# A change to a kernel

A Trainium2 kernel in raw Bass. Each change is traced through the code before it is run; then its result is given, and at the end why.

## The inputs

From the reference program:

~~~python
kernel_name = 'mk_prb_d1_jaxref_r8_0e9f28'
_drawn_inputs = setup_inputs
def setup_inputs(seed: int=0):
    np.random.seed(seed)
    _w = jnp.asarray
    def _L0_attn_setup():
        import jax, jax.numpy as jnp
        import numpy as np
        N_EMBD = 128
        N_HEAD = 16
        HEAD_DIM = N_EMBD // N_HEAD
        LATENT_DIM = N_EMBD // 2
        B, T = (4, 256)
        key = jax.random.key(seed)
        ks = jax.random.split(key, 5)
        def init(k, fan_in, fan_out):
            bound = 1.0 / np.sqrt(fan_in)
            return jax.random.uniform(k, (fan_in, fan_out), jnp.float32, -bound, bound)
        return {'x': jax.random.normal(ks[0], (B, T, N_EMBD), jnp.float32), 'Wc_down': init(ks[1], N_EMBD, LATENT_DIM), 'Wq_up': init(ks[2], LATENT_DIM, N_EMBD), 'Wkv_up': init(ks[3], LATENT_DIM, 2 * HEAD_DIM), 'Wc_proj': init(ks[4], N_EMBD, N_EMBD)}
    _L0_attn_in = _L0_attn_setup()
    def _L0_ffn_setup():
        import jax, jax.numpy as jnp
        import numpy as np
        B, S, D = (2, 256, 128)
        E, K, DFF = (8, 2, 4 * 128)
        EPS_GATE = 1e-08
        EPS_LN = 1e-05
        key = jax.random.key(seed)
        ks = jax.random.split(key, 4)
        scaled = lambda k, shape, fan: jax.random.normal(k, shape, jnp.float32) / np.sqrt(fan).astype(np.float32)
        return {'x': jax.random.normal(ks[0], (B, S, D), jnp.float32), 'Wg': scaled(ks[1], (D, E), D), 'bg': jnp.zeros((E,), jnp.float32), 'W1': scaled(ks[2], (E, D, DFF), D), 'b1': jnp.zeros((E, DFF), jnp.float32), 'W2': scaled(ks[3], (E, DFF, D), DFF), 'b2': jnp.zeros((E, D), jnp.float32), 'gamma': jnp.ones((D,), jnp.float32), 'beta': jnp.zeros((D,), jnp.float32)}
    _L0_ffn_in = _L0_ffn_setup()
    _d = {'L0_attn_x': _L0_attn_in['x'], 'L0_attn_Wc_down': _L0_attn_in['Wc_down'], 'L0_attn_Wq_up': _L0_attn_in['Wq_up'], 'L0_attn_Wkv_up': _L0_attn_in['Wkv_up'], 'L0_attn_Wc_proj': _L0_attn_in['Wc_proj'], 'L0_ffn_Wg': _L0_ffn_in['Wg'], 'L0_ffn_bg': _L0_ffn_in['bg'], 'L0_ffn_W1': _L0_ffn_in['W1'], 'L0_ffn_b1': _L0_ffn_in['b1'], 'L0_ffn_W2': _L0_ffn_in['W2'], 'L0_ffn_b2': _L0_ffn_in['b2'], 'L0_ffn_gamma': _L0_ffn_in['gamma'], 'L0_ffn_beta': _L0_ffn_in['beta']}
    _x0 = _d['L0_attn_x']
    _d['L0_attn_x'] = jax.random.normal(jax.random.fold_in(jax.random.key(seed), 1), (16, 512, 128), dtype=_x0.dtype)
    del _x0
    return _d
def setup_inputs(seed=0):
    import zlib
    import numpy as np
    out = dict(_drawn_inputs(seed))
    spreads = {'L0_ffn_bg': (0.0, 0.435),
     'L0_ffn_b1': (0.0, 0.8),
     'L0_ffn_b2': (0.0, 0.605),
     'L0_ffn_gamma': (1.0, 0.6),
     'L0_ffn_beta': (0.0, 0.8)}
    factors = {'L0_attn_Wc_down': 3.915,
     'L0_attn_Wq_up': 8.0,
     'L0_attn_Wkv_up': 3.992,
     'L0_attn_Wc_proj': 3.981}
    for name, (base, spread) in spreads.items():
        noise = np.random.default_rng([zlib.crc32(name.encode()), seed]).standard_normal(out[name].shape)
        drawn = base * np.exp(spread * noise) if base else spread * noise
        out[name] = jnp.asarray(drawn.astype(out[name].dtype))
    for name, factor in factors.items():
        out[name] = (out[name] * factor).astype(out[name].dtype)
    return out
~~~

## The kernel

This version passes the check below. Parts that the changes do not touch are left out, as marked.

~~~python
from contextlib import ExitStack
import concourse.bass as bass
from concourse import mybir
F32 = mybir.dt.float32
F32R = mybir.dt.float32r
BF16 = mybir.dt.bfloat16
ALU = mybir.AluOpType
ACT = mybir.ActivationFunctionType
AX_X = mybir.AxisListType.X
P = 128
D = 128
NB = 16
T = 512
TT = T // P
NT = NB * TT
H = 16
DH = D // H
LAT = 64
G = 4
NJ = H // G
NSTEP = NB * NJ
E = 8
F = 512
FC = F // P
NC = E * FC
SCALE = 1.0 / float(DH) ** 0.5
EPS_LN = 1e-5
EPS_GATE = 1e-8
C_ID = 0
C_CAUSAL = C_ID + P
C_CAUSALT = C_CAUSAL + P
C_NEGQ = C_CAUSALT + P
C_NEGK = C_NEGQ + 1
C_ONEK = C_NEGK + 1
C_HALF = C_ONEK + 1
C_MONE = C_HALF + TT
C_LESS = C_MONE + TT
C_END = C_LESS + E * E
R_MAX = 3 * DH
MX_UNITS = ((0, 0, 4), (1, 0, 2), (1, 2, 2)) + tuple((i, g, 1) for i in (2, 3) for g in range(G))
EX_UNITS = tuple((i, g, 1) for i in (0, 1) for g in range(G)) + ((2, 0, 2), (2, 2, 2), (3, 0, 4))
NU = len(MX_UNITS)
assert len(EX_UNITS) == NU
RING = 3
EX_DONE = tuple(1 + max(w for w in range(NU) if EX_UNITS[w][0] == i) for i in range(TT))
def bank_freed(w):
    before = [v - NU for v in range(NU) if v % RING == w % RING] + [v for v in range(w) if v % RING == w % RING]
    return before[-1] + 1
ROUTER_OPS = 21
KEY_DMAS = 16 * G
ROW_DMAS = 16 * 2 * TT
RING_H = 8
LW2 = 3
C_TURN = 8
C_STATS = C_TURN + 1
C_NORM = C_STATS + 3
def build(nc, x, wcd, wqu, wkvu, wcp, wg, bg, w1, b1, w2, b2, gamma, beta, const, selc, resid, out):
    with ExitStack() as ctx:
        def sb(name, shape, dt=F32, scope=ctx):
            return scope.enter_context(nc.sbuf_tensor(name, shape, dt))
        def sem(name):
            return ctx.enter_context(nc.semaphore(name))
# ... lines 63 to 82 left out
        A = lambda name, shape, dt=F32: sb(name, shape, dt, scope_a)
# ... lines 84 to 130 left out
        B = lambda name, shape, dt=F32: sb(name, shape, dt, scope_b)
# ... lines 132 to 150 left out
        ps = ctx.enter_context(nc.psum_tensor("ps", [P, 8, T], F32))
        PS_MX, PS_EX, PS_PV, PS_MISC = 0, RING, 2 * RING, 2 * RING + 1
# ... lines 153 to 176 left out
        def seq_rows(view, b):
            return view[b, :, :, :] if isinstance(b, int) else \
                view[bass.ds(b, 1), :, :, :].rearrange("a p i d -> p (a i) d")
        def stage(it, u, lag, n_all, unroll, per=1):
            assert (u - lag) % per == 0
            n = it * (unroll // per) + (u - lag) // per
            if isinstance(it, int) and not 0 <= n < n_all:
                return None
            return n
        def trips(eng, body, head=1):
            for it in range(head):
                body(it)
            with eng.Fori(head, NB // 2 - 1) as it:
                body(it)
            body(NB // 2 - 1)
        def loops(eng, body, lags, n_steps, unroll, head=1):
            total = -(-(n_steps + max(lags)) // unroll)
            full = n_steps // unroll
            for it in range(head):
                body(it)
            with eng.Fori(head, full) as it:
                body(it)
            for it in range(full, total):
                body(it)
        block = ctx.enter_context(nc.Block())
        LAGA = dict(x=0, st=1, xT=2, kv=3, v=4, q=4, lg=5, mx=5, m=6, w=6, ex=7, rt=8, pv3=8, pvT=8, yT=13, c=14)
        SEQ = ("x", "st", "xT", "kv", "v", "lg", "w", "rt", "yT", "c")
        XSLOT = {LAGA[w] % 4: w for w in ("kv", "v", "yT", "c")}
        X2SLOT = {LAGA[w] % 4: w for w in ("xT", "lg")}
        def a_idx(it, u, what):
            per = 4 if what in SEQ else 1
            if (u - LAGA[what]) % per:
                return None
            return stage(it, u, LAGA[what], NB if per == 4 else NSTEP, 8, per)
        def a_par(u, what):
            per = 4 if what in SEQ else 1
            return (u - LAGA[what]) // per
        def plain(eng):
            eng.sem_inc(s_passed, 1)
        def pair(b, it, u, what):
            return b // 2 if isinstance(b, int) else it + a_par(u, what) // 2
# ... lines 218 to 247 left out
            def load_w(k):
                e = k // 2
                if k >= 2:
                    sp.wait_ge(s["wl"], k - 1)
                if k % 2 == 0:
                    sp.dma_start(wraw[:, 0, :], w1[e, :, :]).then_inc(ld["w1"], 16)
                else:
                    sp.dma_start(wraw[:, 1, :].rearrange("p (c d) -> p c d", c=FC),
                                 w2[e, :, :].rearrange("(c p) d -> p c d", p=P)).then_inc(ld["w2"], 16)
            def rows(par):
                return xin[:, par, :].rearrange("p (i d) -> p i d", i=TT)
# ... lines 259 to 276 left out
                                             ms[r * G * TT + i:(r + 1) * G * TT:TT, a_par(u, "m") % 2, :].bitcast(F32))\
                                    .then_inc(s_mrow[r4], 16)
                    b = a_idx(it, u, "kv")
                    if b is not None:
                        par = a_par(u, "kv") % 2
                        sp.wait_ge(s["kf"], b + 1)
                        if not (isinstance(b, int) and b < 2):
                            sp.wait_ge(s["ex_ps"], (4 * b - 4) * NU)
                        else:
                            sp.wait_ge(s["kone"], 1)
                        for g in range(G):
                            r = slice(32 * g, 32 * g + R_MAX)
                            sp.dma_start(kpad[r, par, g, :].bitcast(F32), kf[r, :].bitcast(F32))\
                                .then_inc(s_kpad[par], 16)
                    b = a_idx(it, u, "yT")
                    if b is not None:
                        par = a_par(u, "yT") % 2
                        if not (isinstance(b, int) and b < 2):
                            sp.wait_ge(s_xr[par], pair(b, it, u, "yT") * 16)
                        sp.dma_start(rows(par), seq_rows(x_v, b)).then_inc(s_xa[par], 16)
                    b = a_idx(it, u, "c")
                    if b is not None:
                        par = a_par(u, "c") % 2
                        sp.wait_ge(s["xo"], b + 1)
                        sp.dma_start(seq_rows(resid_v, b), rows(par)).then_inc(s_xr[par], 16)
            loops(sp, body, LAGA.values(), NSTEP, 8, head=3)
            sp.dma_start(gam[:, :], gamma.rearrange("(a d) -> a d", a=1).to_broadcast([P, D])).then_inc(ld["gam"], 16)
            sp.dma_start(bet[:, :], beta.rearrange("(a d) -> a d", a=1).to_broadcast([P, D])).then_inc(ld["bet"], 16)
            for par in range(2):
                sp.wait_ge(s_xr[par], 16 * (NB // 2))
            sp.wait_ge(s["xo"], NB)
            sp.wait_ge(s["cz"], 1)
            sp.dma_start(selcw[0:2 * E, :], selc).then_inc(ld["sel"], 16)
            def body_b(it):
                for par in range(2):
                    b = it * 2 + par
                    if not (isinstance(b, int) and b < 2):
                        sp.wait_ge(s["fo"], b - 1)
                    sp.dma_start(rows(par), seq_rows(resid_v, b)).then_inc(s_xb[par], 16)
                    if not (isinstance(b, int) and b == 0):
                        store(b - 1, (par + 1) % 2)
            def store(b, par):
                sp.wait_ge(s["fo"], b + 1)
                sp.dma_start(seq_rows(out_v, b), fo[:, par, :].rearrange("p (i d) -> p i d", i=TT))\
                    .then_inc(s_out[par], 16)
            trips(sp, body_b)
            store(NB - 1, 1)
            for par in range(2):
                sp.wait_ge(s_out[par], 16 * (NB // 2))
        @block.tensor
        def _(pe):
            def mm3(o, ah, al, bh, bl, start=True, stop=True, skip=False):
                pe.matmul(o, ah, bh, start=start, stop=False, skip_group_check=skip)
                pe.matmul(o, ah, bl, start=False, stop=False, skip_group_check=skip)
                return pe.matmul(o, al, bh, start=False, stop=stop, skip_group_check=skip)
            pe.wait_ge(ld["cst"], 16)
            pe.wait_ge(ld["wcd"], 16)
            pe.transpose(ps[0:LAT, 0, 0:P], wcd_s[:, :], ident).then_inc(s["wcdT_ps"], 1)
            pe.wait_ge(s["wcdT"], 1)
            pe.wait_ge(ld["wqu"], 16)
            pe.wait_ge(ld["wkvu"], 16)
            pe.matmul(ps[:, 1, 0:D + 2 * DH], wcdT[:, :], wup[:, :], start=True, stop=True).then_inc(s["fold_ps"], 1)
            pe.wait_ge(ld["b1"], 16)
            pe.transpose(ps[:, 2, 0:NC], b1r[:, :], ident[0:NC, 0:NC]).then_inc(s["b1_ps"], 1)
            pe.wait_ge(s["wgl"], 1)
            pe.wait_ge(s["wstl"], 1)
            pe.wait_ge(s["const_b"], 2)
            pe.wait_ge(s["kone"], 1)
            pe.wait_ge(s["vone"], 1)
            pe.wait_ge(s["b1T"], 1)
            def misc_wait(it, u, slot):
                for sm, v in misc_freed(it, u, slot):
                    pe.wait_ge(sm, v)
            def body(it):
                for u in range(8):
                    n_mx, n_ex = a_idx(it, u, "mx"), a_idx(it, u, "ex")
                    first = isinstance(it, int) and it == 0
                    masks = []
                    def max_scores(w):
                        i, g0, gn = MX_UNITS[w]
                        cols = (i + 1) * P
                        r4, kb = a_par(u, "mx") % 4, (a_par(u, "mx") // 4) % 2
                        if w == 0:
                            pe.wait_ge(s["qs"], n_mx + 1)
                            if a_par(u, "mx") % 4 == 0:
                                pe.wait_ge(s_kpad[kb], ((n_mx // 8 if isinstance(n_mx, int) else it + a_par(u, "mx") // 8)
                                                        + 1) * KEY_DMAS)
                        if not (first and n_mx == 0 and w < RING):
                            pe.wait_ge(s["mx"], n_mx * NU + bank_freed(w))
                        heads = lambda a: a.rearrange("p (g c) -> p g c", g=gn)
                        o = heads(ps[:, PS_MX + w % RING, 0:gn * cols])
                        mm = pe.matmul(o, qs[:, r4, bass.ts(i, P)], kpad[:, kb, g0:g0 + gn, 0:cols], start=True,
                                       stop=(gn == 1), skip_group_check=True)
                        if gn == 1:
                            mm.then_inc(s["mx_ps"], 1)
                        else:
                            masks.append((o[:, :, i * P:cols], causal_b, "mx_ps"))
                    def exp_scores(w):
                        i, g0, gn = EX_UNITS[w]
                        cols = T - i * P
                        r4, kb = a_par(u, "ex") % 4, (a_par(u, "ex") // 4) % 2
                        if w == 0:
                            pe.wait_ge(s_mrow[r4], (n_ex // 4 + 1) * ROW_DMAS if isinstance(n_ex, int) else
                                       (it * 2 + a_par(u, "ex") // 4 + 1) * ROW_DMAS)
                        if not (first and n_ex == 0 and w < RING):
                            pe.wait_ge(s["ex"], n_ex * NU + bank_freed(w))
                        o = ps[:, PS_EX + w % RING, 0:gn * cols].rearrange("p (g c) -> p g c", g=gn)
                        for h in range(gn):
                            pe.matmul(o[:, h, :], kpad[:, kb, g0 + h, bass.ts(i, P)], qs[:, r4, i * P:T],
                                      start=(h == 0), stop=False, skip_group_check=True)
                        masks.append((o[:, :, 0:P], causal_t, "ex_ps"))
                    def units(*ws):
                        masks.clear()
                        for w in ws:
                            if n_mx is not None:
                                max_scores(w)
                            if n_ex is not None:
                                exp_scores(w)
                        for o, mask, done in masks:
                            mask = mask[:, :].rearrange("p (g c) -> p g c", g=1).to_broadcast([P, o.shape[1], P])
                            pe.matmul(o, ident_b[:, :], mask, start=False, stop=True, skip_group_check=True)\
                                .then_inc(s[done], 1)
                    def pv(i, what="ex"):
                        n = a_idx(it, u, what)
                        if n is None:
                            return
                        vb = (a_par(u, what) // 4) % 2
                        if i == 0 and not (isinstance(n, int) and n == 0):
                            pe.wait_ge(s["pvs"], n)
                        pe.wait_ge(s["ex"], n * NU + EX_DONE[i])
                        for g in range(G):
                            mm = pe.matmul(ps[32 * g:32 * g + 32, PS_PV, i * P:T], vv[:, vb, i, :],
                                           pp[:, i % 2, g, 0:T - i * P], start=(i == 0), stop=(i == TT - 1))
                        mm.then_inc(s["pv"], 1)
                    def q_proj():
                        n = a_idx(it, u, "q")
                        if n is None:
                            return
                        misc_wait(it, u, "q")
                        j, kb = a_par(u, "q") % 4, (a_par(u, "q") // 4) % 2
                        mm3(misc, wsth[:, j, :], wstl[:, j, :], xh[:, kb, :], xl[:, kb, :]).then_inc(s["q_ps"], 1)
                    def max_rows():
                        n = a_idx(it, u, "m")
                        if n is None:
                            return
                        misc_wait(it, u, "m")
                        pe.wait_ge(s["nm"], n + 1)
                        pe.transpose(misc[0:2 * G * TT, 0:P], nmhl[:, a_par(u, "m") % 2, :], ident)\
                            .then_inc(s["mT_ps"], 1)
                    def pv_turn():
                        n = a_idx(it, u, "pvT")
                        if n is None:
                            return
                        misc_wait(it, u, "pvT")
                        pe.wait_ge(s["pvs"], n + 1)
                        for i in range(TT):
                            t = pe.transpose(misc[:, bass.ts(i, P)], pvs[:, bass.ts(i, P)], ident)
                        t.then_inc(s["pvT_ps"], 1)
                    def extra(slot):
                        what = (XSLOT if slot == "x" else X2SLOT).get(u % 4)
                        n = None if what is None else a_idx(it, u, what)
                        if n is None:
                            return
                        misc_wait(it, u, slot)
                        par = a_par(u, what) % 2
                        if what == "kv":
                            pe.wait_ge(s["xl"], n + 1)
                            mm3(misc, wsth[:, NJ, :], wstl[:, NJ, :], xh[:, par, :], xl[:, par, :])\
                                .then_inc(s["kv_ps"], 1)
                        elif what == "v":
                            pe.wait_ge(s["kvs"], n + 1)
                            for i in range(TT):
                                t = pe.transpose(misc[:, bass.ts(i, P)], kvs[:, bass.ts(i, P)], ident)
                            t.then_inc(s["v_ps"], 1)
                        elif what == "xT":
                            pe.wait_ge(s["xn"], n + 1)
                            for i in range(TT):
                                t = pe.transpose(misc[:, bass.ts(i, P)], xn[:, par, bass.ts(i, P)], ident)
                            t.then_inc(s["xT_ps"], 1)
                        elif what == "lg":
                            for i in range(TT):
                                o = misc[:, i * 2 * E:(i + 1) * 2 * E]
                                pe.matmul(o, xh[:, par, bass.ts(i, P)], wghl[:, :], start=True, stop=False)
                                t = pe.matmul(o[:, 0:E], xl[:, par, bass.ts(i, P)], wghl[:, 0:E],
                                              start=False, stop=True)
                            t.then_inc(s["lg_ps"], 1)
                        elif what == "yT":
                            for i in range(TT):
                                t = pe.transpose(misc[:, bass.ts(i, P)], y[:, par, i, :], ident)
                            t.then_inc(s["yT_ps"], 1)
                        else:
                            pe.wait_ge(s["yT"], n + 1)
                            for i in range(TT):
                                t = pe.matmul(misc[:, bass.ts(i, P)], yT[:, bass.ts(i, P)], wcp_s[:, :],
                                              start=True, stop=True)
                            t.then_inc(s["c_ps"], 1)
                    units(0)
                    pv(3, "pv3")
                    units(1)
                    max_rows()
                    units(2)
                    units(3)
                    q_proj()
                    units(4)
                    units(5)
                    pv(0)
                    units(6)
                    pv_turn()
                    units(7)
                    units(8)
                    pv(1)
                    extra("x")
                    units(9)
                    units(10)
                    extra("x2")
                    pv(2)
            loops(pe, body, LAGA.values(), NSTEP, 8, head=2)
            pe.wait_ge(s["selr"], 1)
            pe.wait_ge(s["wl"], 2 * E)
            pe.wait_ge(s["b2l"], 1)
            def turn_out(b, par):
                pe.wait_ge(s["fadd"], (b + 1) * (E - 1))
                if not (isinstance(b, int) and b == 0):
                    pe.wait_ge(s["fz"], b)
                for i in range(TT):
                    o = misc[:, bass.ts(i, P)]
                    pe.matmul(o, cws[0:2 * E, par, bass.ts(i, P)], b2h[:, :], start=True, stop=False)
                    pe.matmul(o, cws[0:2 * E, par, bass.ts(i, P)], b2l[:, :], start=False, stop=False)
                    t = pe.matmul(o, facc[:, par, bass.ts(i, P)], ident, start=False, stop=True)
                t.then_inc(s["ft_ps"], 1)
            def second(b, c):
                e, k = c // FC, c % FC
                if k == 0 and not (isinstance(b, int) and b == 0 and e < 2):
                    pe.wait_ge(s["yw"], b * E + e - 1)
                pe.wait_ge(s["hl"], b * NC + c + 1)
                mm3(ps[:, 4 + e % 2, :], w2h[:, bass.ts(c, P)], w2l[:, bass.ts(c, P)],
                    hh[:, c % RING_H, :], hl[:, c % RING_H, :], start=(k == 0), stop=(k == FC - 1))\
                    .then_inc(s["y_ps"], 1)
            def body_b(it):
                for par in range(2):
                    b = it * 2 + par
                    first = isinstance(b, int) and b == 0
                    for c in range(NC):
                        if c == 0:
                            pe.wait_ge(s["zl"], b + 1)
                        if not (first and c < 4):
                            pe.wait_ge(s["hf"], b * NC + c - 3)
                        mm3(ps[:, c % 4, :], w1h[:, bass.ts(c, P)], w1l[:, bass.ts(c, P)],
                            zh[:, par, :], zl[:, par, :]).then_inc(s["h_ps"], 1)
                        if c == 1:
                            pe.wait_ge(s["cwst"], b + 1)
                            if not first:
                                pe.wait_ge(s["cwb"], b * E)
                            for i in range(TT):
                                t = pe.transpose(ps[0:2 * E, 6, bass.ts(i, P)], cwst[:, bass.ts(i, 2 * E)], ident)
                            t.then_inc(s["ct_ps"], 1)
                        if c % FC == FC - 1:
                            e = c // FC
                            if e == 0:
                                pe.wait_ge(s["cws"], b + 1)
                            else:
                                pe.wait_ge(s["cwb"], b * E + e)
                            pe.matmul(ps[:, 6, :], selr[:, bass.ts(e, P)], cws[:, par, :], start=True, stop=True)\
                                .then_inc(s["cb_ps"], 1)
                        if c == C_TURN and not first:
                            turn_out(b - 1, (par + 1) % 2)
                        if c >= LW2:
                            second(b, c - LW2)
                        elif not first:
                            second(b - 1, NC + c - LW2)
            trips(pe, body_b)
            for c in range(NC - LW2, NC):
                second(NB - 1, c)
            turn_out(NB - 1, 1)
        @block.scalar
        def _(act):
            def copy(o, i):
                return act.activation(o, i, ACT.Copy)
            act.wait_ge(ld["cst"], 16)
            copy(causal_b[:, :], cst[:, C_CAUSAL:C_CAUSAL + P])
            copy(causal_t[:, :], cst[:, C_CAUSALT:C_CAUSALT + P]).then_inc(s["const_b"], 1)
            copy(ident_b[:, :], ident).then_inc(s["const_b"], 1)
            act.wait_ge(s["wcdT_ps"], 1)
            copy(wcdT[:, :], ps[0:LAT, 0, 0:P]).then_inc(s["wcdT"], 1)
            act.wait_ge(s["fold_ps"], 1)
            copy(wfold[:, :], ps[:, 1, 0:D + 2 * DH]).then_inc(s["fold"], 1)
            act.wait_ge(s["b1_ps"], 1)
            copy(b1T[:, :], ps[:, 2, 0:NC]).then_inc(s["b1T"], 1)
            act.wait_ge(ld["wg"], 16)
            copy(wghl[:, 0:E], wg_s[:, :]).then_inc(s["wgh"], 1)
            act.wait_ge(ld["b2"], 32)
            copy(b2h[:, :], b2r[:, :]).then_inc(s["b2h"], 1)
            act.wait_ge(s["wst"], 1)
            copy(wsth[:, :, :], wst[:, :, :]).then_inc(s["wsth"], 1)
            def body(it):
                for u in range(8):
                    n_ex = a_idx(it, u, "ex")
                    def exp_unit(w):
                        if n_ex is None:
                            return
                        i, g0, gn = EX_UNITS[w]
                        cols = T - i * P
                        act.wait_ge(s["ex_ps"], n_ex * NU + w + 1)
                        if g0 == 0 and not (isinstance(n_ex, int) and n_ex == 0 and i < 2):
                            act.wait_ge(s["pv"], n_ex * TT + i - 1)
                        act.activation(pp[:, i % 2, g0:g0 + gn, 0:cols],
                                       ps[:, PS_EX + w % RING, 0:gn * cols].rearrange("p (g c) -> p g c", g=gn),
                                       ACT.Exp, scale=SCALE).then_inc(s["ex"], 1)
                    exp_unit(0)
                    n = a_idx(it, u, "pvT")
                    if n is not None:
                        act.wait_ge(s["pv"], (n + 1) * TT)
                        if not (isinstance(n, int) and n == 0):
                            act.wait_ge(s["pvT_ps"], n)
                        copy(pvs[:, :], ps[:, PS_PV, :]).then_inc(s["pvs"], 1)
                    exp_unit(1)
                    n = a_idx(it, u, "m")
                    if n is not None:
                        act.wait_ge(s["mT_ps"], n + 1)
                        if not (isinstance(n, int) and n < 2):
                            r4 = (a_par(u, "m") - 2) % 4
                            act.wait_ge(s_mrow[r4], ((n - 2) // 4 + 1) * ROW_DMAS if isinstance(n, int) else
                                        (it * 2 + (a_par(u, "m") - 2) // 4 + 1) * ROW_DMAS)
                        copy(ms[:, a_par(u, "m") % 2, :], misc[0:2 * G * TT, 0:P]).then_inc(s["mT"], 1)
                    exp_unit(2)
                    exp_unit(3)
                    n = a_idx(it, u, "q")
                    if n is not None:
                        act.wait_ge(s["q_ps"], n + 1)
                        if not (isinstance(n, int) and n < 2):
                            act.wait_ge(s["qs"], n - 1)
                        copy(qh[:, a_par(u, "q") % 2, :], misc).then_inc(s["qh"], 1)
                    for w in range(4, 9):
                        exp_unit(w)
                    what = XSLOT[u % 4]
                    n = a_idx(it, u, what)
                    if n is not None:
                        par = a_par(u, what) % 2
                        if what == "kv":
                            act.wait_ge(s["kv_ps"], n + 1)
                            if not (isinstance(n, int) and n == 0):
                                act.wait_ge(s["kf"], n)
                                act.wait_ge(s["v_ps"], n)
                            copy(kh[:, :], misc).then_inc(s["kh"], 1)
                            copy(kvs[:, :], misc).then_inc(s["kvs"], 1)
                        elif what == "v":
                            act.wait_ge(s["v_ps"], n + 1)
                            if not (isinstance(n, int) and n < 2):
                                act.wait_ge(s["pv"], (4 * n - 4) * TT)
                            copy(vv[:, par, :, 0:DH], misc.rearrange("p (i c) -> p i c", i=TT)
                                 [:, :, R_MAX:R_MAX + DH]).then_inc(s["v"], 1)
                        elif what == "yT":
                            act.wait_ge(s["yT_ps"], n + 1)
                            if not (isinstance(n, int) and n == 0):
                                act.wait_ge(s["c_ps"], n)
                            copy(yT[:, :], misc).then_inc(s["yT"], 1)
                    for w in range(9, NU):
                        exp_unit(w)
                    b = a_idx(it, u, "xT")
                    if b is not None:
                        act.wait_ge(s["xT_ps"], b + 1)
                        if not (isinstance(b, int) and b < 2):
                            act.wait_ge(s["q_ps"], 4 * b - 4)
                            act.wait_ge(s["lg_ps"], b - 1)
                        copy(xh[:, a_par(u, "xT") % 2, :], misc).then_inc(s["xh"], 1)
                        copy(xT[:, bass.ts(b, T)], misc).then_inc(s["xT"], 1)
                    b = a_idx(it, u, "lg")
                    if b is not None:
                        act.wait_ge(s["lg_ps"], b + 1)
                        if not (isinstance(b, int) and b == 0):
                            act.wait_ge(s["lg2"], b)
                        copy(lgs[:, :, :, :].rearrange("p i r e -> p (i r e)"), misc[:, 0:TT * 2 * E])\
                            .then_inc(s["lgs"], 1)
                    b = a_idx(it, u, "w")
                    if b is not None:
                        act.wait_ge(s["lt"], b + 1)
                        w = w_r[:, a_par(u, "w") % 2, :, :]
                        act.activation(w, w, ACT.Exp).then_inc(s["rexp"], 1)
            loops(act, body, LAGA.values(), NSTEP, 8, head=2)
            act.wait_ge(s["xo"], NB)
            act.wait_ge(ld["sel"], 16)
            copy(selr[:, :], selcw[:, :]).then_inc(s["selr"], 1)
            def split_x(b, par, first):
                if not first:
                    act.wait_ge(s["h_ps"], (b - 1) * NC)
                copy(zh[:, par, :], xT[:, bass.ts(b, T)]).then_inc(s["zh"], 1)
            split_x(0, 0, True)
            def body_b(it):
                for par in range(2):
                    b = it * 2 + par
                    first = isinstance(b, int) and b == 0
                    if first:
                        act.wait_ge(s["cw"], NB)
                    else:
                        act.wait_ge(s["ct_ps"], b)
                    copy(cwst[:, :], cwhl[:, bass.ts(b, TT), :].bitcast(F32).rearrange("p i r -> p (i r)"))\
                        .then_inc(s["cwst"], 1)
                    for c in range(NC):
                        act.wait_ge(s["h_ps"], b * NC + c + 1)
                        if not (first and c < 4):
                            act.wait_ge(s["hl"], b * NC + c - 3)
                        act.activation(hf[:, c % 4, :], ps[:, c % 4, :], ACT.Gelu, bias=b1T[:, c:c + 1])\
                            .then_inc(s["hf"], 1)
                        if c % 2:
                            act.wait_ge(s["hf"], b * NC + c + 1)
                            if not (first and c < RING_H):
                                act.wait_ge(s["y_ps"], b * NC + c - RING_H + 1)
                            copy(hh[:, c % RING_H, :], hf[:, c % 4, :]).then_inc(s["hh_a"], 1)
                        if c == 2:
                            act.wait_ge(s["ct_ps"], b + 1)
                            if not (isinstance(b, int) and b < 2):
                                act.wait_ge(s["ft_ps"], b - 1)
                            else:
                                act.wait_ge(s["cz"], 2)
# ... lines 691 to 872 left out
            def split_x(b, par):
                dve.wait_ge(s["zh"], b + 1)
                dve.tensor_tensor(zl[:, par, :], xT[:, bass.ts(b, T)], zh[:, par, :].bitcast(F32), ALU.subtract)\
                    .then_inc(s["zl"], 1)
# ... lines 877 to 890 left out
            def out_stats(b):
                dve.wait_ge(s["ft_ps"], b + 1)
                if not (isinstance(b, int) and b == 0):
                    dve.wait_ge(s["fz"], b)
                for i in range(TT):
                    t = dve.bn_stats(fst[:, i, :], misc[:, bass.ts(i, D)])
                t.then_inc(s["fst"], 1)
                dve.wait_ge(s["fst"], b + 1)
                plain(dve)
                for i in range(TT):
                    t = dve.bn_aggr(fmv[:, i, :], fst[:, i, :])
                t.then_inc(s["fmv"], 1)
            def out_norm(b, i):
                if i == 0:
                    dve.wait_ge(s["frs"], b + 1)
                    dve.wait_ge(s["fmv"], b + 1)
                    if not (isinstance(b, int) and b == 0):
                        dve.wait_ge(s["fo"], b)
                t = dve.tensor_scalar(fz[:, bass.ts(i, D)], misc[:, bass.ts(i, D)], fmv[:, i, 0:1],
                                      frs[:, i:i + 1], ALU.subtract, ALU.mult)
                if i == TT - 1:
                    t.then_inc(s["fz"], 1)
# ... lines 913 to 951 left out
            def deviations(b, par):
                pool.wait_ge(s["mv"], b + 1)
                if not (isinstance(b, int) and b < 2):
                    pool.wait_ge(s["xn"], b - 1)
                plain(pool)
                pool.tensor_scalar(veps[:, par, :], mv[:, par, :, 1], EPS_LN, None, ALU.add).then_inc(s["veps"], 1)
                pool.wait_ge(s["veps"], b + 1)
                pool.tensor_tensor(rstd[:, par, :], veps[:, par, :], half, ALU.pow).then_inc(s["rstd"], 1)
            def router(b, par):
                count = [0]
                def then(ins):
                    count[0] += 1
                    ins.then_inc(s["rp"], 1)
                    pool.wait_ge(s["rp"], b * ROUTER_OPS + count[0])
                def sum8(o, full, a, n):
                    then(pool.tensor_tensor(a[:, 0:n, 0:4], full[:, :, 0:4], full[:, :, 4:8], ALU.add))
                    then(pool.tensor_tensor(a[:, 0:n, 0:2], a[:, 0:n, 0:2], a[:, 0:n, 2:4], ALU.add))
                    then(pool.tensor_tensor(o, a[:, 0:n, 0], a[:, 0:n, 1], ALU.add))
# ... lines 970 to 1003 left out
            def split_w(k):
                e, raw = k // 2, wraw[:, k % 2, :]
                hi, lo = ((w1h, w1l), (w2h, w2l))[k % 2]
                pool.wait_ge(ld["w1"] if k % 2 == 0 else ld["w2"], 16 * (e + 1))
                pool.tensor_copy(hi[:, bass.ts(e, F)], raw).then_inc(s["wh"], 1)
                pool.wait_ge(s["wh"], k + 1)
                pool.tensor_tensor(lo[:, bass.ts(e, F)], raw, hi[:, bass.ts(e, F)].bitcast(F32), ALU.subtract)\
                    .then_inc(s["wl"], 1)
            def body(it):
                for u in range(8):
                    b = a_idx(it, u, "st")
                    if b is not None:
                        deviations(b, a_par(u, "st") % 2)
                    b = a_idx(it, u, "rt")
                    if b is not None:
                        router(b, a_par(u, "rt") % 2)
                    if isinstance(it, int) and 8 * it + u < 2 * E:
                        split_w(8 * it + u)
# ... lines 1022 to 1025 left out
            def deviation_out(b):
                pool.wait_ge(s["fmv"], b + 1)
                plain(pool)
                pool.tensor_scalar(fve[:, :], fmv[:, :, 1], EPS_LN, None, ALU.add).then_inc(s["fve"], 1)
                pool.wait_ge(s["fve"], b + 1)
                if not (isinstance(b, int) and b == 0):
                    pool.wait_ge(s["fz"], b)
                pool.tensor_tensor(frs[:, :], fve[:, :], half, ALU.pow).then_inc(s["frs"], 1)
# ... lines 1034 to 1063 left out
_INS = ["L0_attn_x", "L0_attn_Wc_down", "L0_attn_Wq_up", "L0_attn_Wkv_up", "L0_attn_Wc_proj", "L0_ffn_Wg",
        "L0_ffn_bg", "L0_ffn_W1", "L0_ffn_b1", "L0_ffn_W2", "L0_ffn_b2", "L0_ffn_gamma", "L0_ffn_beta"]
def kernel(**inputs):
# ... lines 1067 to 1088 left out
    for name, a in [(n, inputs[n]) for n in _INS] + [("const", const), ("selc", selc)]:
        a = _np.ascontiguousarray(a)
        arrays[f"in_{name}_dram"] = a
        args.append(nc.dram_tensor(f"in_{name}_dram", a.shape, _mybir.dt.from_np(a.dtype), kind="ExternalInput").ap())
    out = nc.dram_tensor("out_0_dram", (NB, T, D), _mybir.dt.float32, kind="ExternalOutput").ap()
    resid = nc.dram_tensor("resid", (NB, T, D), _mybir.dt.float32, kind="Internal").ap()
# ... lines 1095 to 1098 left out
~~~

## The check

Each version is built for the chip and then run in the instruction-level simulator with its race detector on. The run must end, and the outputs must be finite and agree with the reference within bounds. A version can fail by a data race, a semaphore race, a deadlock, NaN or inf, wrong values, a read of memory that it has not written, or a refusal by the build. The simulator fills memory that was never written with NaN and refuses most reads of bytes that still belong to an earlier tile.

## Change 1, to the kernel above

~~~diff
--- before.py
+++ after.py
@@ -474,20 +474,16 @@
                     pv(3, "pv3")
                     units(1)
                     max_rows()
-                    units(2)
-                    units(3)
+                    units(2, 3)
                     q_proj()
-                    units(4)
-                    units(5)
+                    units(4, 5)
                     pv(0)
                     units(6)
                     pv_turn()
-                    units(7)
-                    units(8)
+                    units(7, 8)
                     pv(1)
                     extra("x")
-                    units(9)
-                    units(10)
+                    units(9, 10)
                     extra("x2")
                     pv(2)
             loops(pe, body, LAGA.values(), NSTEP, 8, head=2)
~~~

### Trace

1. The diff has one hunk, in the PE `body`. `units(2); units(3)` becomes `units(2, 3)`, and likewise (4, 5), (7, 8) and (9, 10). `units(0)`, `units(1)` and `units(6)` stay single, and `max_rows`, `q_proj`, `pv`, `pv_turn` and `extra` keep their places. It touches PSUM banks 0-2 (`PS_MX`) and 3-5 (`PS_EX`), and the semaphores `mx_ps`, `ex_ps`, `mx` and `ex`. No buffer, shape or operand is new.

2. What reorders inside a pair? `units` runs `masks.clear()`, then for each w `max_scores(w)` and `exp_scores(w)`, and only then the loop over `masks`. For (2, 3) the PE stream was mx2, ex2, mask mx2, mask ex2, mx3, ex3, mask ex3. It becomes mx2, ex2, mx3, ex3, mask mx2, mask ex2, mask ex3.

3. Could two units of one pair share a bank? w % 3 gives (2, 0), (1, 2), (1, 2) and (0, 1). All are distinct, so no open group is cleared by its partner's `start=True`. That worry closes on `PS_MX + w % RING`.

4. Could a pair wait on its own deferred mask? `bank_freed` gives w=2: the previous step's unit 8, +1; w=3: 1; w=4: 2; w=5: 3; w=7: 5; w=8: 6; w=9: 7; w=10: 8. So unit 3 needs unit 0 read, 5 needs 2, 8 needs 5 and 10 needs 7. Each of those units belongs to an earlier `units` call, whose masks are already issued. On ACT, `exp_unit(2)` sits behind `mT_ps`, fed by `max_rows()` before the pair (2, 3). `exp_unit(4)` waits `pv` at n·TT, from the previous step's pv3. `exp_unit(8)` waits n·TT+1, from `pv(0)` issued before the pair (7, 8). No cycle appears in the printed lines; the DVE body is partly left out.

5. Does `ex_ps` still count units in order? `exp_scores` never increments directly; every unit appends one mask, and masks run in append order. For (2, 3) ex2's mask precedes ex3's, so ACT's `act.wait_ge(s["ex_ps"], n_ex * NU + w + 1)` still names the right unit. The same holds for the other pairs.

6. Does `mx_ps` still count units in order? `MX_UNITS` is w0 (0,0,4), w1 (1,0,2), w2 (1,2,2), then w3 to w10 with gn = 1. `max_scores` has two paths: `if gn == 1: mm.then_inc(s["mx_ps"], 1)` on the score matmul itself, otherwise `masks.append((o[:, :, i * P:cols], causal_b, "mx_ps"))`, which increments at the mask matmul.
   For n_mx = 0: w0's mask makes 1 and w1's mask makes 2. In `units(2, 3)` mx2 increments nothing. mx3 has gn = 1 and raises the count to 3. The mask of w2 comes afterwards and raises it to 4.
   Before the change, 3 meant that w2's mask into bank 2 was complete. Now it means that w3's scores in bank 0 are complete, while the mask matmul into bank 2 is still to come.

7. Does that matter to the reader? The DVE `reduce` is left out. The PE's `pe.wait_ge(s["mx"], n_mx * NU + bank_freed(w))` shows that units are consumed one count each in order, and ACT's twin ring waits for w + 1. A reducer of w2 that waits for n·11 + 3 starts reading bank 2 after mx3. The PE then issues `pe.matmul(o, ident_b[:, :], mask, start=False, ...)` into columns 128:256 of each of bank 2's two heads, with nothing between them. The Trainium skill's PSUM page says a TensorE write and a VectorE access to one bank and quadrant at once is a `PSUM_COLLISION`; the chip does not arbitrate. The skill also says matmuls complete in program order, so mx3's increment really does precede the mask.

8. Is it confined to one trip? The middle trip n = 20 has base 220: 223 comes from mx3 and 224 from w2's mask. At the last step, n = 63, base 693 gives 696 and 697. By `units(4, 5)` the count is whole again. The pairs (4, 5), (7, 8) and (9, 10) have gn = 1 in both mx units, so they keep their order.

9. Would it show as wrong values instead? An unmasked maximum is only a larger shift for the exponent, so values may well survive. The increments all come from one engine in order, so it is not a semaphore race either. What is left is an unordered PSUM read and write on bank 2 at every step. The one doubt is the unseen reducer, which could wait for a later count. Forecast: the race detector reports the DVE read of unit 2 against the deferred mask matmul.

Verdict before the run: it fails with a data race (chance of passing: 14 in 100).

### Result

The version failed with a data race.

~~~text
PsumBankConflict: PSUM bank conflict (core 0): DVE READ(ps) and the earlier PE WRITE(ps) both use PSUM bank 2, partitions 0-31, and nothing orders them: the earlier instruction is PE instruction #24 and engine DVE is only synchronized with PE instructions through #23.
Prior Instruction I-645 :  PE Matmult out=[dt.float32@ps_set+1152:[[4096, 128], [256, 2], [1, 128]]] in=[dt.bfloat16@causal_b_set:[[128, 128], [0, 2], [1, 128]], dt.bfloat16@ident_b_set:[[128, 128], [1, 128]]] start_tensor_calc=False stop_tensor_calc=True tile_size=(128, 128) tile_position=(0, 0)  update:S[s_mx_ps]++1
Current Instruction I-8175 : DVE TensorReduce wait:S[s_mx_ps]>=3 out=[dt.float32@nm_set+9:[[16, 128], [4, 2]]] in=[dt.float32@ps_set+1024:[[4096, 128], [256, 2], [1, 256]]] op=AluOpType.max axis=AxisListType.X negate=True  update:S[s_mx]++1
~~~

## Trying a fix

Step 6 already finds this fault. I-8175 is the DVE reduce waiting for `s_mx_ps` >= 3, and I-645 is unit 2's deferred mask into bank 2, PE #24. Unit 3's direct increment in `units(2, 3)` supplies the 3, so synchronization ends at #23. Unit 2's mask must count before unit 3's scores.

~~~diff
--- before.py
+++ after.py
@@ -388,7 +388,12 @@
                     def units(*ws):
                         masks.clear()
+                        late = []
                         for w in ws:
                             if n_mx is not None:
-                                max_scores(w)
+                                if any(m[2] == "mx_ps" for m in masks):
+                                    assert MX_UNITS[w][2] == 1
+                                    late.append(w)
+                                else:
+                                    max_scores(w)
                             if n_ex is not None:
                                 exp_scores(w)
@@ -397,4 +402,6 @@
                             pe.matmul(o, ident_b[:, :], mask, start=False, stop=True, skip_group_check=True)\
                                 .then_inc(s[done], 1)
+                        for w in late:
+                            max_scores(w)
                     def pv(i, what="ex"):
                         n = a_idx(it, u, what)
~~~

The pair (2, 3) now issues mx2, ex2, ex3, the three masks, then mx3. Unit 2's mask makes count 3 and unit 3's scores make 4, while the masks stay together. The waits of ex3 and mx3 need only unit 0 of their rings, issued earlier, so no cycle appears. The other pairs have no pending mx mask and keep their order. The remaining risk is a fault hidden by this one or resting on left-out DVE lines. Chance of passing: 90 in 100.

The patched version passed the check.

The run confirms that issuing unit 3's scores after unit 2's mask removes the conflict; the patched version was not run on a chip. It cures the fault and keeps all four pairs merged, but gives up issuing unit 3's max scores before the masks. On the first two max steps "the three masks" is one, since `n_ex` is still `None`. No other pair holds a deferred max mask, so nothing else needs mending.

## Why change 1 failed

A count names a unit only if every unit's increment comes in unit order. `max_scores` breaks that rule inside a merged call when a unit whose increment waits for its mask precedes one with `gn == 1`. Before the change, each call of `units` issued its masks before the next call began.

A chip could be harmed too if the two overlap in time (not run). The Trainium skill's PSUM page says that a TensorE write and a VectorE read in one bank and quadrant at once raise `PSUM_COLLISION`, and that the reader mostly gets wrong data.

The trace in hindsight. The forecast was right, and step 6 decided it. Step 7 left the reducer's wait to inference from left-out lines; the message settles it with `S[s_mx_ps]>=3` and a read at `ps_set+1024`. That also closes step 9's doubt about a later count.

Step 7's "with nothing between them" is false beyond the first two max steps. There `n_ex` is set, so `exp_scores(3)` puts a wait on `s["ex"]` and a score matmul between unit 3's scores and unit 2's mask. Step 2 lists that matmul itself. On the first step the phrase holds, as #23 and #24 show. Step 9's remark that values may survive was not tested by a run.

To carry over. When units of work that share one counting semaphore are batched, recount which instruction gives each increment: if some units signal at once and others from a deferred list, a later unit's signal can stand in for an earlier unit that is unfinished.
